# A change to a kernel

A Trainium2 kernel in raw Bass. Each change is traced through the code before it is run; then its result is given, and at the end why.

## The inputs

The reference program's inputs, by name, type and shape:

~~~text
L0_attn_x: float32 [4, 2048, 256]
L0_attn_in_proj_w: float32 [256, 768]
L0_attn_in_proj_b: float32 [768]
L0_attn_out_proj_w: float32 [256, 256]
L0_attn_out_proj_b: float32 [256]
L0_attn_freqs: float32 [2, 3]
L0_attn_mlp_w1: float32 [2, 7, 64]
L0_attn_mlp_b1: float32 [2, 64]
L0_attn_mlp_w2: float32 [2, 64, 64]
L0_attn_mlp_b2: float32 [2, 64]
L0_attn_mlp_w3: float32 [2, 64, 256]
L0_attn_mlp_b3: float32 [2, 256]
L0_attn_decay: float32 [2, 256]
L0_attn_conv_w: float32 [2, 3, 1, 256]
L0_attn_conv_b: float32 [2, 256]
L0_attn_gate_w: float32 [2, 256, 256]
L0_attn_gate_b: float32 [2, 256]
L0_ffn_fast_b: float32 [16, 16]
L0_ffn_w_fc: float32 [1024, 256]
L0_ffn_w_proj: float32 [256, 1024]
L0_ffn_u: float32 [1024, 16]
L0_ffn_v: float32 [16, 256]
L0_ffn_gate: float32 []
~~~

## The kernel

This version passes the check below. Parts that the changes do not touch are left out, as marked.

~~~python
from contextlib import ExitStack
import concourse.bass as bass
from concourse import mybir
F32 = mybir.dt.float32
F32R = mybir.dt.float32r
I32 = mybir.dt.int32
ALU = mybir.AluOpType
ACT = mybir.ActivationFunctionType
AX = mybir.AxisListType
P = 128
B, L, D = 4, 2048, 256
KT = D // P
HID, RANK = 1024, 16
HT = HID // P
ORDERS, FO, EMB = 2, 64, 3
CH = 512
TT = CH // P
CPB = L // CH
NCH = B * CPB
NA = L // P
BW = 64
SIDES = P // BW
# ... lines 23 to 31 left out
GC = 8
PAIR = GC // SIDES // SIDES
GROUPS = ORDERS * D // GC
# ... lines 35 to 40 left out
TIME_ROW = 64
KEPT = NCH // ORDERS + 1
FIRST_KEPT = NCH - KEPT
GATES = NCH - KEPT
PARTS = 4
HALF = PARTS * RANK
def setup_stage(nc, hbm, ident, bv_row, flag, V, GC1, Wv, Win, Wgate, eps, half, load_x, load_taps, norm, tern, ranks, fscale, stored):
    (in_w, in_b, out_b, freqs, w1, b1, w2, b2, w3, b3, decay, gate_w, fast_b, w_fc, w_proj, u, v, gate,
     filters, fc_t, u_t, v_t, proj_t, scales) = hbm
    with ExitStack() as ctx:
        def sb(name, shape, dt=F32):
            return ctx.enter_context(nc.sbuf_tensor(name, shape, dt))
        def sem(name):
            return ctx.enter_context(nc.semaphore(name))
        Vf = V[:, :, :, :].rearrange("p c n a -> p (c n a)")
        Gf = GC1[:, :, :, :].rearrange("p c n a -> p (c n a)")
        hT = Vf[:, 0:4 * L].rearrange("p (w j) -> p w j", w=4)
        fc_nat = Vf[:, 8192:10240].rearrange("p (m d) -> p m d", m=HT)
        fc_tern = Vf[:, 10240:12288].rearrange("p (m d) -> p m d", m=HT)
        pr_nat = Vf[:, 12288:14336].rearrange("p (k h) -> p k h", k=KT)
        pr_tern = Vf[:, 14336:16384].rearrange("p (k h) -> p k h", k=KT)
        warm = hT[:, 3, 0:CH]
        t = Gf[:, 0:L]
        jint = Gf[:, L:2 * L].bitcast(I32)
        enc = Gf[:, 2 * L:3 * L]
        rnd = Gf[0:TIME_ROW, 3 * L:4 * L]
        h1, h2 = Gf[:, 4 * L:5 * L], Gf[:, 5 * L:6 * L]
# ... lines 68 to 78 stand in the diff
        b1s = sb("b1s", [ORDERS * FO, 1])
        b2s = sb("b2s", [ORDERS * FO, 1])
        b3s = sb("b3s", [P, ORDERS * KT])
        dec = sb("dec", [P, ORDERS * KT])
        ndec = sb("ndec", [P, ORDERS * KT])
        zpad = sb("zpad", [P, 4, BW - 1])
        ones = sb("ones", [P, P])
        table = sb("sin_table", [P, 1])
        junk = Gf[:, L:5 * L].rearrange("p (w j) -> p w j", w=4)
        win_f = sb("win_f", [P, KT, ORDERS * D])
        srow = sb("scale_row", [P, D])
        gw_f = sb("gw_f", [P, ORDERS * KT, D])
        us = sb("us", [P, HT, RANK])
        vs = sb("vs", [RANK, D])
        fbT = sb("fbT", [RANK, RANK])
        gcol = sb("gcol", [P, 1])
        fsc = fscale
        finv = sb("finv", [P, HT])
        vrank = sb("vstack", [P, KT, PARTS, RANK], F32R)
# ... lines 98 to 100 left out
        diag = sb("diag", [P, KT, P])
        peaks = sb("peaks", [P, 2, 4])
        reach = sb("reach", [1, 1 + GROUPS])
        pair_reach = sb("pair_reach", [1, ORDERS, SIDES * SIDES, GROUPS // ORDERS])
        ps = ctx.enter_context(nc.psum_tensor("ps_setup", [P, 8, 512], F32))
        lower, upper = (ps[:, i:i + 4, :].rearrange("p a b -> p (a b)") for i in (0, 4))
        rank_in, filter_in, proj_in = sem("rank_in"), sem("filter_in"), sem("proj_in")
        fc_in, down_in = sem("fc_nat_in"), sem("down_nat_in")
# ... lines 109 to 126 stand in the diff
        @block.sync
        def _(sp):
            def load(dst, src, s):
                sp.dma_start(dst, src).then_inc(s, 16)
            sp.wait_ge(zeros_ready, 1)
            for o in range(ORDERS):
                load(freq[32 * o:32 * o + 2 * EMB, :],
                     bass.AP(freqs.tensor, o * EMB, [[0, 2], [1, EMB], [1, 1]]), freq_in)
            sp.wait_ge(zeros_ready, 4)
            for o in range(ORDERS):
                load(w1s[32 * o:32 * o + 2 * EMB, o * FO:(o + 1) * FO], w1[o, 0:2 * EMB, :], layer1_in)
            load(w1s[TIME_ROW:TIME_ROW + 1, :].rearrange("p (o f) -> p o f", o=ORDERS),
                 bass.AP(w1.tensor, 2 * EMB * FO, [[1, 1], [(2 * EMB + 1) * FO, ORDERS], [1, FO]]), layer1_in)
            load(b1s[:, :], bass.AP(b1.tensor, 0, [[1, ORDERS * FO], [1, 1]]), layer1_in)
            load(b2s[:, :], bass.AP(b2.tensor, 0, [[1, ORDERS * FO], [1, 1]]), filter_in)
# ... lines 142 to 152 stand in the diff
            load(Wv[:, :, :], rows_in[:, :, 0:D], proj_in)
            for side in range(SIDES):
                load(bv_row[side * BW:(side + 1) * BW, :].rearrange("p (h c) -> p h c", h=KT),
                     bass.AP(in_b.tensor, side * BW, [[0, BW], [P, KT], [1, BW]]), proj_in)
            load_taps(sp)
            rows = filters.rearrange("(w p) j -> p w j", p=P)
            sp.wait_ge(pad_ready, 1)
            load(rows[:, 0:KT, L:PADDED], zpad[:, 0:KT, :], small_stored)
# ... lines 161 to 168 stand in the diff
                    load(by_input[:, k, :, at:at + L], hT[:, w, :], stored)
# ... lines 170 to 184 stand in the diff
        @block.gpsimd
# ... lines 186 to 194 stand in the diff
                               pattern=[[-1, P]], channel_multiplier=1).then_inc(ident_ready, 1)
            pool.memset(eps[:, :], 1e-5).then_inc(eps_ready, 1)
            pool.memset(half[:, :], -0.5).then_inc(eps_ready, 1)
# ... lines 198 to 203 stand in the diff
            pool.tensor_tensor(Wgate[1][:, :, :], gw_f[:, :, :], Wgate[0][:, :, :].bitcast(F32), ALU.subtract)
        @block.vector
        def _(dve):
            steps = [0]
            def link(ins):
                steps[0] += 1
                ins.then_inc(dve_step, 1)
# ... lines 211 to 231 stand in the diff
                dve.scalar_tensor_tensor(out=turns[:, cols], in0=rnd[:, cols], scalar=ROUND, in1=turns[:, cols],
                                         op0=ALU.subtract, op1=ALU.subtract).then_inc(angle_ready, 1)
            dve.wait_ge(filter_in, 16 * FILTER_LOADS)
# ... lines 235 to 243 stand in the diff
                link(last)
                for i in range(m):
                    last = dve.scalar_tensor_tensor(out=tern[:, i, :], in0=nat[:, i, :], scalar=th[:, i:i + 1],
                                                    in1=tern[:, i, :], op0=ALU.is_gt, op1=ALU.subtract)
                last.then_inc(tern_ready, 1)
            def thresholds(nat, sc, th, m, width):
                link(dve.tensor_reduce(sc[:, :], nat, AX.X, ALU.add, apply_absolute_value=True))
# ... lines 251 to 317 stand in the diff
            for j in range(4):
# ... lines 319 to 356 stand in the diff
            pe.wait_ge(filter_in, 16 * FILTER_LOADS)
# ... lines 358 to 400 stand in the diff
    eng.sem_inc(passed, 1)
def split_mm(pe, out, w, x, start, stop, **more):
    pe.matmul(out, w[0], x[0], start=start, stop=False, **more)
    pe.matmul(out, w[1], x[0], start=False, stop=False, **more)
    return pe.matmul(out, w[0], x[1], start=False, stop=stop, **more)
def norm_steps(xt, norms, eps, half, x_loaded, stat_done, aggr_done, rstd_step, xn_ready, dve_passed, pool_passed):
    stats, mv, ve, rs, nt = norms[:, :, 0:6], norms[:, :, 6:8], norms[:, :, 8], norms[:, :, 9], norms[:, :, 10]
    def statistics(dve, c, c0, first=False):
        if not first:
            dve.wait_ge(xn_ready, c)
        dve.wait_ge(x_loaded[c0 % 2], (c - c0 % 2) * 8 + 16)
        for i in range(TT):
            dve.bn_stats(stats[:, i, :], xt[c0 % 2][:, i, :]).then_inc(stat_done, 1)
        for i in range(TT):
            wait_alone(dve, stat_done, 4 * c + i + 1, dve_passed)
            dve.bn_aggr(mv[:, i, :], stats[:, i, :]).then_inc(aggr_done, 1)
    def rstd(pool, c, first=False):
# ... lines 418 to 421 left out
        pool.tensor_tensor(ve, mv[:, :, 1], eps[:, :], ALU.add).then_inc(rstd_step, 1)
# ... lines 423 to 425 left out
        pool.tensor_tensor(nt, rs, rs, ALU.mult).then_inc(rstd_step, 1)
        pool.wait_ge(rstd_step, r + 3)
        pool.tensor_tensor(nt, nt, ve, ALU.mult).then_inc(rstd_step, 1)
        wait_alone(pool, rstd_step, r + 4, pool_passed)
        pool.tensor_scalar(nt, nt, -0.5, 1.5, ALU.mult, ALU.add).then_inc(rstd_step, 1)
        pool.wait_ge(rstd_step, r + 5)
        pool.tensor_tensor(rs, rs, nt, ALU.mult).then_inc(rstd_step, 1)
# ... lines 433 to 441 left out
def project_stage(nc, x, xnT_hbm, gc2_hbm, ident, bv_row, V, GC1, Wv, Win, Wgate, eps, xt, x_loaded, xn_ready, norm, taps, bias_in, gc2_saved, xn, xcs, load_ahead, stored):
    with ExitStack() as ctx:
        def sb(name, shape, dt=F32):
            return ctx.enter_context(nc.sbuf_tensor(name, shape, dt))
        def sem(name):
            return ctx.enter_context(nc.semaphore(name))
        statistics, rstd, normalise = norm
        xnT = sb("xnT", [P, KT, CH])
        ctrl = [sb(f"ctrl{i}", [P, 4, CH + 2]) for i in range(2)]
        table = sb("table", [P, 1])
        xc = sb("xc", [P, 4, CH])
# ... lines 453 to 497 left out
        def _(sp):
            sp.sem_inc(gc2_saved, 16)
            def load_x(c, c0):
                sp.dma_start(xt[c0 % 2][:, :, :], x_tile(x, c)).then_inc(x_loaded[c0 % 2], 16)
            def step(s, s0):
# ... lines 503 to 520 left out
                if back:
                    wait_alone(sp, gc_done, 4 * s + 4, sp_passed)
                    sp.dma_start(gc2_hbm[bass.ds(s - 1, 1)].rearrange("c p k t -> (c p) k t"), xc[:, KT:2 * KT, :]).then_inc(gc2_saved, 16)
            steps(sp, step)
        @block.gpsimd
        def _(pool):
# ... lines 527 to 532 left out
        def _(dve):
# ... lines 534 to 605 left out
        def _(act):
            act.activation(table[:, :], eps[:, 0:1], ACT.Sigmoid)
            act.wait_ge(bias_in, 16 * 11)
            def step(s, s0):
# ... lines 610 to 615 left out
                def first_tap(c):
                    if back:
                        act.wait_ge(halo_done, 4 * s + c + 1)
                        act.activation(mixed(c), tapped(ctrl[1 - par], c, 0), ACT.Identity, bias=kb[:, c:c + 1],
                                       scale=kw[:, c, 0:1]).then_inc(tap0_done, 1)
                def high(c):
                    if back:
                        act.wait_ge(xc_ready, 4 * s + c + 1)
                        act.activation(blocks(xcs[c // KT][0][:, c % KT, :]), mixed(c), ACT.Copy).then_inc(xc_hi_done, 1)
# ... lines 625 to 668 left out
        def _(pe):
# ... lines 670 to 736 left out
def position(p):
    return (FIRST_KEPT + p) % NCH
def channels(m, g):
    return m * (GPI * PAIR) + g * PAIR
def mix_stage(nc, xf_saved, gc2_saved, x, filters, v_t, proj_t, xnT_hbm, xf_hbm, out_b, scales, flag, V, GC1, T, tern, ranks, zs, zhi, fscale, xm, T_loaded, w_in, first_in, xn_loaded, load_T, load_tokens,
              out, load_gates, load_sum, load_wo, ident, splits, gc2, sums, yg, gc2_loaded, sum_loaded, wo_in):
    with ExitStack() as ctx:
        def sb(name, shape, dt=F32):
            return ctx.enter_context(nc.sbuf_tensor(name, shape, dt))
        def sem(name):
            return ctx.enter_context(nc.semaphore(name))
        wproj = sb("wproj", [P, HT, D], F32R)
        vrank = sb("vrank", [P, KT, PARTS, RANK], F32R)
# ... lines 750 to 752 left out
        srow = sb("srow", [P, D])
# ... lines 754 to 758 left out
        py = [ctx.enter_context(nc.psum_tensor(f"py{i}", [P, SIDES, 2 * PAIR, B, NB], F32)) for i in range(2)]
# ... lines 760 to 774 left out
        sq_done, r_hi_done = sem("sq_done"), sem("r_hi_done")
        r_split = sem("r_split")
# ... lines 777 to 782 left out
        out_tiles = out.rearrange("n (q i p) d -> (n q) p i d", i=TT, p=P)
# ... lines 784 to 786 left out
        out_mm, out_ready = sem("out_mm"), sem("out_ready")
        out_saved = [sem(f"out_saved{i}") for i in range(KEPT)]
# ... lines 789 to 792 left out
        kept = GC1[:, :, :, :].rearrange("p c n a -> p (c n a)")[:, 0:KEPT * TT * D].rearrange("p (c i d) -> p c i d", i=TT, d=D)
# ... lines 794 to 805 left out
        def _(sp):
# ... lines 807 to 810 left out
            def loads(order, far):
                def body(m, it, first):
                    for g in range(GPI):
                        G = it * GPI + g
                        def load(buf, A0, count, s):
                            load_T(sp, buf, order, channels(m, g), A0, count, s)
# ... lines 817 to 827 left out
                        if far:
                            if first and g == 0:
                                sp.wait_ge(T_loaded[1], 16 * SIDES)
                            wait_alone(sp, group_mm, G + 2, sp_passed)
                            for j in range(FARS):
                                load(T[1 - g % 2], NEAR + MID + NEAR * j, NEAR, far_loaded)
                                wait_alone(sp, far_used, G * FARS + (j + 1), sp_passed)
                if order == 0:
                    lagging(sp, order, body)
                    return
                for m in range(ITERS):
                    body(m, m + ITERS, False)
# ... lines 840 to 845 stand in the diff
                piece = m * KT + g // KT - 1
                if g % KT and 0 <= piece < GATES * KT:
                    load_gates(sp, piece // KT, (piece % KT,))
            def gates(p):
                wait_alone(sp, yg_ready, p - GATES + 3, sp_passed)
                load_gates(sp, p)
            def stages(far):
                for order in range(ORDERS):
                    loads(order, far)
                for p in range(GATES, NCH):
                    gates(p)
                    if p >= KEPT:
                        wait_alone(sp, out_saved[p - KEPT], 16, sp_passed)
# ... lines 859 to 864 left out
        def _(pool):
# ... lines 866 to 868 left out
            def load_xb(it, first=False, kept=False):
# ... lines 870 to 877 left out
                pool.tensor_tensor(buf, buf, bo_row[:, :].unsqueeze(1).broadcast_to([P, TT, D]), ALU.add).then_inc(xb_biased, 1)
# ... lines 879 to 882 left out
            pool.dma_start(srow[:, :], bass.AP(scales.tensor, 0, [[0, P], [1, D]])).then_inc(srow_in, 16)
# ... lines 884 to 899 left out
            load_xb(FIRST_KEPT, kept=True)
# ... lines 901 to 903 left out
            load_xb(FIRST_KEPT + 1, kept=True)
            with pool.Fori(FIRST_KEPT // 2 + 1, NCH // 2 - 1) as pair:
                for i in range(2):
                    c = pair * 2 + (1 + i)
# ... lines 908 to 918 stand in the diff
                dve.memset(rows[HALF:P, :].bitcast(F32), 0.0).then_inc(rest_zero, 1)
# ... lines 920 to 926 stand in the diff
            dve.sem_inc(out_ready, 2)
            dve.sem_inc(out_mm, 2)
            dve.wait_ge(srow_in, 16)
            def scale(it):
                dve.wait_ge(proj_mm, it * HT + HT + 2)
                dve.tensor_tensor(pp[:, :, :], pp[:, :, :], srow[:, :].unsqueeze(1).broadcast_to([P, TT, D]), ALU.mult).then_inc(scaled, 1)
            def add(it, buf):
                dve.wait_ge(scaled, it + 1)
                dve.wait_ge(xb_biased, it + 1)
                dve.tensor_tensor(buf, pp[:, :, :], buf, ALU.add).then_inc(xf_ready, 1)
            def square(it, m):
                j = m % 2
                dve.wait_ge(relu_done, it * HT + (m + 3))
                dve.tensor_tensor(r[j][:, :], r[j][:, :], r[j][:, :], ALU.mult).then_inc(sq_done, 1)
            def low(it, m):
                j = m % 2
                dve.wait_ge(r_hi_done, it * HT + (m + 1))
                dve.tensor_tensor(r_lo[j][:, :], r[j][:, :], r_hi[j][:, :].bitcast(F32), ALU.subtract).then_inc(r_split, 1)
            def rank_rows(it):
                dve.wait_ge(z_hi_done, it + 1)
                dve.tensor_tensor(zs[0:HALF, :], zbank, zhi.bitcast(F32), ALU.subtract).then_inc(z_ready, 1)
            def blocks(rows):
                return rows.rearrange("p k (t j) -> p k t j", j=BW)
            def gated(p):
                dve.wait_ge(yT_mm, p + 1)
                dve.wait_ge(gc2_loaded[p % GATES], (p // GATES + 1) * (16 * KT))
                dve.tensor_tensor(blocks(yg[p % 2]), pT[p % 2].rearrange("p t k j -> p k t j"), blocks(gc2[p % GATES]), ALU.mult).then_inc(yg_ready, 1)
            def yg_low(p):
                dve.wait_ge(yg_hi_done, p + 1)
                dve.tensor_tensor(ygs[p % 2][1], yg[p % 2], ygs[p % 2][0].bitcast(F32), ALU.subtract).then_inc(yg_split, 1)
            def summed(p):
# ... lines 958 to 961 left out
                else:
                    dve.wait_ge(sum_loaded[p - KEPT], 16 * KT)
                dve.tensor_tensor(buf, po[p % 2], buf, ALU.add).then_inc(out_ready, 1)
            def body(order, m, it, first):
# ... lines 966 to 969 left out
                for g in range(GPI):
                    G = it * GPI + g
                    closing = g == 0 and not first
                    out = Vs[:, :, bass.ds(channels(m, g), PAIR), :]
                    y = py[g % 2][:, :, 0:PAIR, :, :].rearrange("p r l n a -> p r l (n a)")
                    dve.wait_ge(group_mm, G + 3)
                    if order == 0:
                        dve.tensor_tensor(out, y, Gs[:, :, bass.ds(channels(m, g), PAIR), :], ALU.mult).then_inc(y_out, 1)
                    else:
                        dve.tensor_copy(out, y).then_inc(y_out, 1)
                    square(it, 2 * g)
                    if closing:
                        scale(it - 1)
                    low(it, 2 * g)
                    if closing:
                        add(it - 1, kept_sum(m) if order else xb[:, :, :])
                    square(it, 2 * g + 1)
                    if last and g == 1:
                        dve.wait_ge(wo_hi_ready, 1)
                        dve.tensor_tensor(wos[1][:, :, :], wo, wos[0][:, :, :].bitcast(F32), ALU.subtract).then_inc(wo_split, 1)
                    if g < GPI - 1:
                        low(it, 2 * g + 1)
            for order in range(ORDERS):
                lagging(dve, order, lambda m, it, first: body(order, m, it, first), True)
# ... lines 994 to 1007 left out
        def _(act):
            act.dma_start(vrank[:, :, :, :].bitcast(F32), v_t).then_inc(vrank_in, 16)
            act.dma_start(wproj[:, :, :].bitcast(F32), proj_t).then_inc(w_in[2], 16)
            act.sem_inc(relu_done, 2)
            def window(order, m, it, g):
# ... lines 1013 to 1016 left out
                act.activation(vwin[g % 2][:, :, :, :, :].rearrange("p b l n a -> p b l (n a)"),
                               Vs[:, :, bass.ds(channels(m, g), PAIR), :], ACT.Copy).then_inc(window_done, 1)
            act.wait_ge(mask_ready, 1)
            def rank_high(it):
                act.wait_ge(z_mm, it + 1)
                act.activation(zhi, zbank, ACT.Identity, scale=lowmask[:, :]).then_inc(z_hi_done, 1)
            def activate(it, m, last=False):
# ... lines 1024 to 1026 left out
                act.activation(r[j][:, :], pf[:, j, :], ACT.Relu, scale=fscale[:, m:m + 1]).then_inc(relu_done, 1)
# ... lines 1028 to 1031 left out
                act.activation(r_hi[j][:, :], r[j][:, :], ACT.Copy).then_inc(r_hi_done, 1)
            def body(order, m, it, last):
                for g in range(GPI):
# ... lines 1035 to 1041 left out
                    if last and order == ORDERS - 1 and g == 0:
                        act.wait_ge(wo_in, 16 * KT)
                        act.wait_ge(fc_mm, (NCH - 1) * HT + HT)
                        act.activation(wos[0][:, :, :], wo, ACT.Copy).then_inc(wo_hi_ready, 1)
# ... lines 1046 to 1048 left out
            for order in range(ORDERS):
                with act.Fori(0, ITERS - 1) as m:
                    body(order, m, m + ITERS * order, False)
                body(order, ITERS - 1, ITERS * order + ITERS - 1, True)
            def high(c, i):
                act.wait_ge(yg_ready, c + 3)
                act.wait_ge(out_mm, c + 1)
                act.activation(ygs[i][0], yg[i], ACT.Copy).then_inc(yg_hi_done, 1)
# ... lines 1057 to 1065 stand in the diff
            pe.sem_inc(proj_mm, 2)
            pe.sem_inc(xf_ready, 1)
            tail = pe.value_load(flag[0:1, 0:1], min_val=0, max_val=1)
            def tokens(even, part, k):
# ... lines 1070 to 1110 left out
            def mixed(order, far):
                def body(m, it, first):
                    for g in range(GPI):
                        G = it * GPI + g
                        def conv(tile, l, A0, count):
                            for A in range(A0, A0 + count):
                                j = A - A0 if order else A0 + count - 1 - A
                                for side in range(SIDES):
                                    rows = slice(side * BW, (side + 1) * BW)
# ... lines 1120 to 1157 left out
            def projected(p):
                i = p % 2
                pe.wait_ge(yg_split, p + 1)
                pe.wait_ge(out_ready, p + 1)
# ... lines 1162 to 1187 left out
def conv_ffn_kernel(nc, x, in_w, in_b, out_w, out_b, freqs, w1, b1, w2, b2, w3, b3, decay, conv_w, conv_b,
                    gate_w, gate_b, fast_b, w_fc, w_proj, u, v, gate, out):
    filters = nc.dram_tensor("filters", [ORDERS * D, PADDED], F32).ap()
    fc_t = nc.dram_tensor("fc_t", [P, KT * HID], F32).ap()
    u_t = nc.dram_tensor("u_t", [HALF, HID], F32).ap()
    v_t = nc.dram_tensor("v_t", [P, KT, PARTS, RANK], F32).ap()
# ... lines 1194 to 1198 left out
    with ExitStack() as ctx:
        def sb(name, shape, dt=F32):
            return ctx.enter_context(nc.sbuf_tensor(name, shape, dt))
        ident = sb("ident", [P, P])
# ... lines 1203 to 1220 left out
        gc2_saved = ctx.enter_context(nc.semaphore("gc2_saved"))
        with ExitStack() as weights:
            xt = [lead[:, i * TT * D:(i + 1) * TT * D].rearrange("p (i d) -> p i d", i=TT) for i in range(2)]
            Wv = lead[:, 2 * TT * D:2 * TT * D + KT * D].rearrange("p (k d) -> p k d", k=KT)
            Win = [split_a[:, part, :].rearrange("p (k c) -> p k c", k=KT) for part in range(2)]
            xn = [split_b[:, part, :].rearrange("p (k t) -> p k t", k=KT) for part in range(2)]
            xcs = [[xm[:, o, part, :, :] for part in range(2)] for o in range(ORDERS)]
            Wgate = [weights.enter_context(nc.sbuf_tensor(f"wgate_{part}", [P, ORDERS * KT, D], F32R)) for part in ("hi", "lo")]
# ... lines 1229 to 1254 left out
            def load_x(sp):
                for i in range(2):
                    sp.dma_start(xt[i][:, :, :], x_tile(x, i)).then_inc(x_loaded[i], 16)
# ... lines 1258 to 1271 left out
        sums = [Gf[:, j * slot:(j + 1) * slot].rearrange("p (i d) -> p i d", i=TT) for j in range(KEPT)]
# ... lines 1273 to 1278 left out
        def load_gates(sp, p, halves=range(KT)):
# ... lines 1280 to 1310 left out
~~~

## The check

Each version is built for the chip and then run in the instruction-level simulator with its race detector on. The run must end, and the outputs must be finite and agree with the reference within bounds. A version can fail by a data race, a semaphore race, a deadlock, NaN or inf, wrong values, a read of memory that it has not written, or a refusal by the build. The simulator fills memory that was never written with NaN and refuses most reads of bytes that still belong to an earlier tile.

## Change 1, to the kernel above

~~~diff
--- before.py
+++ after.py
@@ -68,11 +68,11 @@
         projT = Gf[:, 6 * L:7 * L]
         ustack = Gf[:, 7 * L:7 * L + HT * HALF].bitcast(F32R).rearrange("p (m s r) -> p m s r", m=HT, r=RANK)
         uscaled = Gf[:, 7 * L + HID:7 * L + HID + HT * RANK].rearrange("p (m r) -> p m r", m=HT)
-        prow = sb("prow", [TIME_ROW, 1], I32)
-        prow_f = sb("prow_f", [TIME_ROW, 1])
-        quarter = sb("quarter", [TIME_ROW, 3])
-        phase = sb("phase", [TIME_ROW, 1])
-        freq = sb("freq", [TIME_ROW, 1])
+        prow = sb("prow", [P, 1], I32)
+        prow_f = sb("prow_f", [P, 1])
+        quarter = sb("quarter", [P, 4])
+        phase = sb("phase", [P, 1])
+        freq = sb("freq", [P, 1])
         w1s = sb("w1s", [P, ORDERS * FO])
         w2s = sb("w2s", [ORDERS * FO, ORDERS * FO])
         w3s = sb("w3s", [ORDERS * FO, ORDERS, D])
@@ -109,18 +109,18 @@
         freq_in, layer1_in, small_stored = sem("freq_in"), sem("layer1_in"), sem("small_stored")
         FREQ_LOADS, RANK_LOADS, LAYER1_LOADS, FILTER_LOADS, PROJ_LOADS = 2, 4, 4, 7, 5
         zeros_ready, ident_zero, ident_ready, iota_ready = sem("zeros_ready"), sem("ident_zero"), sem("ident_ready"), sem("iota_ready")
-        row_ready, warm_ready, rest_ready = sem("row_ready"), sem("warm_ready"), sem("rest_ready")
-        vrank_lo_done = sem("vrank_lo_done")
+        row_ready, warm_ready = sem("row_ready"), sem("warm_ready")
+        TILES = (0, 2, 1, 3)
         dve_step = sem("dve_step")
-        t_ready, t_row_ready, angle_ready, enc_ready = sem("t_ready"), sem("t_row_ready"), sem("angle_ready"), sem("enc_ready")
+        t_ready, turns_ready, angle_ready, enc_ready = sem("t_ready"), sem("turns_ready"), sem("angle_ready"), sem("enc_ready")
         pad_ready, ndec_ready, win_ready, h_ready = sem("pad_ready"), sem("ndec_ready"), sem("win_ready"), sem("h_ready")
-        l1_mm, l2_mm, l3_mm = sem("l1_mm"), sem("l2_mm"), sem("l3_mm")
+        l1_mm, l2_mm, l3_mm = sem("l1_mm"), sem("l2_mm"), [sem(f"l3_mm{w}") for w in range(4)]
         h1_ready, h2_ready = sem("h1_ready"), sem("h2_ready")
         m1_mm, vrank_hi_done, ustack_ready, uT_mm, ranks_ready = sem("m1_mm"), sem("vrank_hi_done"), sem("ustack_ready"), sem("uT_mm"), sem("ranks_ready")
         tern_ready, ternT_mm, ternT_ready = sem("tern_ready"), sem("ternT_mm"), sem("ternT_ready")
         projT_mm, proj_ready, srow_mm, diag_ready = sem("projT_mm"), sem("proj_ready"), sem("srow_mm"), sem("diag_ready")
         peak_ready, peakT_mm, srow_ready = sem("peak_ready"), sem("peakT_mm"), sem("srow_ready")
-        hi_ready, eps_ready = sem("hi_ready"), sem("eps_ready")
+        hi_ready, eps_ready, vrank_ready = sem("hi_ready"), sem("eps_ready"), sem("vrank_ready")
         statistics, rstd, normalise = norm
         ctx.enter_context(nc.allow_non_contiguous_dma(reason="a few small vectors, one value a partition"))
         block = ctx.enter_context(nc.Block())
@@ -142,11 +142,11 @@
             for o in range(ORDERS):
                 rows = slice(o * FO, (o + 1) * FO)
                 load(w2s[rows, rows], w2[o], filter_in)
+            load_x(sp)
             load(dec[:, :], bass.AP(decay.tensor, 0, [[1, P], [P, ORDERS * KT]]), filter_in)
             for o in range(ORDERS):
                 load(w3s[o * FO:(o + 1) * FO, o, :], w3[o], filter_in)
             load(b3s[:, :], bass.AP(b3.tensor, 0, [[1, P], [P, ORDERS * KT]]), filter_in)
-            load_x(sp)
             rows_in = in_w.rearrange("(k p) c -> p k c", p=P)
             load(win_f[:, :, :], rows_in[:, :, D:3 * D], proj_in)
             load(gw_f[:, :, :], gate_w.rearrange("o (k p) c -> p (o k) c", p=P), proj_in)
@@ -161,8 +161,8 @@
             load(rows[:, KT:2 * KT, 0:BW - 1], zpad[:, KT:2 * KT, :], small_stored)
             by_input = filters[0:D].rearrange("(x k l) j -> x k l j", k=KT, l=PAIR)
             by_output = filters[D:2 * D].rearrange("(k g s l) j -> k g s l j", k=KT, s=SIDES, l=PAIR)
-            for w in range(4):
-                sp.wait_ge(h_ready, w + 1)
+            for n, w in enumerate(TILES):
+                sp.wait_ge(h_ready, 2 * n + 2)
                 at = 0 if w < KT else BW - 1
                 o, k = w // KT, w % KT
                 if o == 0:
@@ -170,15 +170,15 @@
                 else:
                     for side in range(SIDES):
                         load(by_output[k, :, side, :, at:at + L], hT[side * BW:(side + 1) * BW, w, :], stored)
-            sp.wait_ge(ustack_ready, 2)
-            load(v_t, vrank[:, :, :, :].bitcast(F32), small_stored)
             sp.wait_ge(ternT_ready, 1)
             load(fc_t, tern.bitcast(F32), stored)
+            sp.wait_ge(vrank_ready, 1)
+            load(v_t, vrank[:, :, :, :].bitcast(F32), small_stored)
             sp.wait_ge(srow_ready, 1)
             load(scales, srow[0:1, :], small_stored)
             sp.wait_ge(ranks_ready, 1)
             load(u_t, ranks.bitcast(F32), stored)
-            sp.wait_ge(proj_ready, 1)
+            sp.wait_ge(proj_ready, 2)
             load(proj_t, projT.rearrange("p (m d) -> p m d", m=HT), stored)
             sp.wait_ge(small_stored, 16 * 4)
             sp.wait_ge(proj_in, 16 * PROJ_LOADS)
@@ -186,9 +186,6 @@
         def _(pool):
             pool.iota(prow[:, :], [[0, 1]], base=0, channel_multiplier=1).then_inc(row_ready, 1)
             pool.iota(jint, [[1, L]], base=0, channel_multiplier=0).then_inc(iota_ready, 1)
-            pool.wait_ge(iota_ready, 1)
-            pool.memset(enc[TIME_ROW:P, :], 0.0).then_inc(rest_ready, 1)
-            pool.wait_ge(rest_ready, 1)
             pool.memset(ident[:, :], 0.0).then_inc(ident_zero, 1)
             pool.wait_ge(ident_zero, 1)
             pool.affine_select(out=ident[:, :], in_=ident[:, :], compare_op=ALU.not_equal, fill=1.0, base=0,
@@ -198,6 +195,9 @@
             pool.wait_ge(eps_ready, 2)
             rstd(pool, 0, True)
             normalise(pool, 0, 0)
+            pool.wait_ge(proj_in, 16 * PROJ_LOADS)
+            pool.tensor_copy(Win[0][:, :, :], win_f[:, :, :]).then_inc(hi_ready, 1)
+            pool.tensor_copy(Wgate[0][:, :, :], gw_f[:, :, :]).then_inc(hi_ready, 1)
             pool.wait_ge(hi_ready, 1)
             pool.tensor_tensor(Win[1][:, :, :], win_f[:, :, :], Win[0][:, :, :].bitcast(F32), ALU.subtract)
             pool.wait_ge(hi_ready, 2)
@@ -211,21 +211,22 @@
                 dve.wait_ge(dve_step, steps[0])
             for buf in (freq[:, :], w1s[:, :], w2s[:, :], w3s[:, :, :]):
                 dve.memset(buf, 0.0).then_inc(zeros_ready, 1)
+            dve.wait_ge(zeros_ready, 1)
+            dve.memset(freq[TIME_ROW:TIME_ROW + 1, :], 1.0)
             dve.memset(ones[:, :], 1.0).then_inc(warm_ready, 1)
             dve.memset(warm, 0.0).then_inc(warm_ready, 1)
             dve.memset(zpad[:, :, :], 0.0).then_inc(pad_ready, 1)
             dve.wait_ge(row_ready, 1)
             link(dve.tensor_copy(prow_f[:, :], prow[:, :]))
-            for i, (first, turn) in enumerate(((EMB, 0.25), (32, -0.25), (32 + EMB, 0.25))):
+            for i, (first, turn) in enumerate(((EMB, 0.25), (32, -0.25), (32 + EMB, 0.25), (TIME_ROW, -0.25))):
                 last = dve.tensor_scalar(quarter[:, i:i + 1], prow_f[:, :], float(first), turn, ALU.is_ge, ALU.mult)
             link(last)
             link(dve.tensor_reduce(phase[:, :], quarter[:, :], AX.X, ALU.add))
-            dve.wait_ge(iota_ready, 1)
-            dve.tensor_scalar(t, jint, 1.0 / (L - 1), None, ALU.mult).then_inc(t_ready, 1)
             dve.wait_ge(t_ready, 1)
             dve.wait_ge(freq_in, 16 * FREQ_LOADS)
+            dve.tensor_scalar(enc, t, freq[:, :], phase[:, :], ALU.mult, ALU.add).then_inc(turns_ready, 1)
+            dve.wait_ge(turns_ready, 1)
             turns = enc[0:TIME_ROW, :]
-            link(dve.tensor_scalar(turns, t[0:TIME_ROW, :], freq[:, :], phase[:, :], ALU.mult, ALU.add))
             for h in range(2):
                 cols = slice(h * L // 2, (h + 1) * L // 2)
                 link(dve.tensor_scalar(rnd[:, cols], turns[:, cols], ROUND, None, ALU.add))
@@ -235,9 +236,6 @@
             link(dve.tensor_scalar(ndec[:, :], dec[:, :], -1.0, None, ALU.mult))
             link(dve.tensor_tensor(ndec[:, :], ndec[:, :], dec[:, :], ALU.min))
             dve.tensor_scalar(ndec[:, :], ndec[:, :], float(L), None, ALU.mult).then_inc(ndec_ready, 1)
-            dve.wait_ge(vrank_hi_done, 1)
-            dve.scalar_tensor_tensor(out=vrank[:, :, PARTS - 1, :], in0=ps[:, 4, 0:KT * RANK].rearrange("p (k r) -> p k r", k=KT), scalar=gcol[:, :],
-                                     in1=vrank[:, :, 0, :].bitcast(F32), op0=ALU.mult, op1=ALU.subtract).then_inc(ustack_ready, 1)
             def ternary(nat, tern, th, m):
                 for i in range(m):
                     last = dve.tensor_scalar(tern[:, i, :], nat[:, i, :], th[:, m + i:m + i + 1], None, ALU.is_lt)
@@ -251,67 +249,79 @@
                 link(dve.tensor_scalar(sc[:, :], sc[:, :], 1.0 / width, 1e-5, ALU.mult, ALU.max))
                 dve.tensor_scalar(th[:, 0:m], sc[:, :], 0.5, None, ALU.mult)
                 link(dve.tensor_scalar(th[:, m:2 * m], sc[:, :], -0.5, None, ALU.mult))
-            def filter_tile(w):
-                dve.wait_ge(win_ready, w + 1)
-                dve.wait_ge(l3_mm, w + 1)
-                features = (upper, lower)[w % 2]
-                dve.scalar_tensor_tensor(out=hT[:, w, :], in0=features[:, ::-1] if w < KT else features,
-                                         scalar=b3s[:, w:w + 1], in1=hT[:, w, :], op0=ALU.add, op1=ALU.mult).then_inc(h_ready, 1)
-                dve.wait_ge(h_ready, w + 1)
+            def filter_tile(n):
+                w = TILES[n]
+                features = (upper, lower)[w // KT]
+                for f in range(2):
+                    cols = slice(f * L // 2, (f + 1) * L // 2)
+                    kept = slice((1 - f) * L // 2, (2 - f) * L // 2) if w < KT else cols
+                    dve.wait_ge(win_ready, 2 * n + f + 1)
+                    dve.wait_ge(l3_mm[w], f + 1)
+                    dve.scalar_tensor_tensor(out=hT[:, w, kept], in0=features[:, cols][:, ::-1] if w < KT else features[:, cols],
+                                             scalar=b3s[:, w:w + 1], in1=hT[:, w, kept], op0=ALU.add, op1=ALU.mult).then_inc(h_ready, 1)
+            def near_peak(n):
+                w = TILES[n]
+                dve.wait_ge(h_ready, 2 * n + 2)
                 part = hT[:, w, L - FAR_FROM:L - MID_FROM] if w < KT else hT[:, w, MID_FROM:FAR_FROM]
                 dve.tensor_reduce(peaks[:, 0, w:w + 1], part, AX.X, ALU.max, apply_absolute_value=True).then_inc(peak_ready, 1)
+            statistics(dve, 0, 0, True)
             dve.wait_ge(fc_in, 16)
             thresholds(fc_nat, fsc, fth, HT, D)
             ternary(fc_nat, fc_tern, fth, HT)
-            statistics(dve, 0, 0, True)
-            filter_tile(0)
-            filter_tile(1)
             dve.wait_ge(rank_in, 16 * RANK_LOADS)
             link(dve.reciprocal(finv[:, :], fsc[:, :]))
             link(dve.tensor_tensor(uscaled, us[:, :, :], finv[:, :].unsqueeze(2).broadcast_to([P, HT, RANK]), ALU.mult))
             link(dve.tensor_copy(ustack, uscaled.unsqueeze(2).broadcast_to([P, HT, PARTS, RANK])))
             dve.tensor_tensor(ustack[:, :, 1, :], uscaled, ustack[:, :, 0, :].bitcast(F32), ALU.subtract).then_inc(ustack_ready, 1)
+            filter_tile(0)
+            filter_tile(1)
+            near_peak(0)
             filter_tile(2)
+            near_peak(1)
             filter_tile(3)
+            near_peak(2)
+            near_peak(3)
             dve.wait_ge(down_in, 16)
             thresholds(pr_nat, psc, pth, KT, HID)
             dve.wait_ge(ident_ready, 1)
             for k in range(KT):
                 last = dve.tensor_scalar(diag[:, k, :], ident[:, :], psc[:, k:k + 1], None, ALU.mult)
             last.then_inc(diag_ready, 1)
+            dve.wait_ge(vrank_hi_done, 1)
+            dve.scalar_tensor_tensor(out=vrank[:, :, PARTS - 1, :], in0=ps[:, 6, 0:KT * RANK].rearrange("p (k r) -> p k r", k=KT), scalar=gcol[:, :],
+                                     in1=vrank[:, :, 0, :].bitcast(F32), op0=ALU.mult, op1=ALU.subtract).then_inc(vrank_ready, 1)
             ternary(pr_nat, pr_tern, pth, KT)
             dve.wait_ge(srow_mm, 1)
-            dve.tensor_copy(srow[:, :], ps[:, 6, 0:D]).then_inc(srow_ready, 1)
+            dve.tensor_copy(srow[:, :], ps[:, 7, 0:D]).then_inc(srow_ready, 1)
             dve.wait_ge(peak_ready, 8)
             dve.tensor_tensor(peaks[:, 0, :], peaks[:, 0, :], peaks[:, 1, :], ALU.max).then_inc(peak_ready, 1)
+            dve.wait_ge(projT_mm, 1)
+            dve.tensor_copy(projT[:, L // 2:L], lower[:, L // 2:L]).then_inc(proj_ready, 1)
             dve.wait_ge(peakT_mm, 1)
-            link(dve.tensor_reduce(reach[:, 0:1], ps[0:1, 5, :], AX.X, ALU.max))
+            link(dve.tensor_reduce(reach[:, 0:1], ps[0:1, 7, :], AX.X, ALU.max))
             link(dve.tensor_reduce(pair_reach[:, :, :, :].rearrange("p o t g -> p (o t g)"),
-                                   ps[0:1, 4, :].rearrange("p (x l) -> p x l", l=PAIR), AX.X, ALU.max))
+                                   ps[0:1, 6, :].rearrange("p (x l) -> p x l", l=PAIR), AX.X, ALU.max))
             link(dve.tensor_reduce(reach[:, 1:1 + GROUPS].rearrange("p (o g) -> p o g", o=ORDERS),
                                    pair_reach[:, :, :, :].rearrange("p o t g -> p o g t"), AX.X, ALU.max))
             link(dve.tensor_scalar(reach[:, :], reach[:, :], LEAST_NORMAL, None, ALU.is_ge))
             dve.tensor_copy(flag[:, :], reach[:, :])
         @block.scalar
         def _(act):
+            act.wait_ge(zeros_ready, 4)
             act.dma_start(fc_nat, w_fc.rearrange("(m p) d -> p m d", p=P)).then_inc(fc_in, 16)
+            act.wait_ge(warm_ready, 1)
+            act.activation(table[:, :], ones[:, 0:1], ACT.Sin)
+            act.wait_ge(iota_ready, 1)
+            act.activation(t, jint, ACT.Copy, scale=1.0 / (L - 1)).then_inc(t_ready, 1)
+            act.dma_start(pr_nat, w_proj.rearrange("(k p) h -> p k h", p=P)).then_inc(down_in, 16)
+            act.dma_start(us[:, :, :], u.rearrange("(m p) r -> p m r", p=P)).then_inc(rank_in, 16)
             act.dma_start(vs[:, :], v).then_inc(rank_in, 16)
             act.dma_start(fbT[:, :], fast_b.rearrange("i j -> j i")).then_inc(rank_in, 16)
             act.dma_start(gcol[:, :], bass.AP(gate.tensor, 0, [[0, P], [1, 1]])).then_inc(rank_in, 16)
-            act.dma_start(pr_nat, w_proj.rearrange("(k p) h -> p k h", p=P)).then_inc(down_in, 16)
-            act.dma_start(us[:, :, :], u.rearrange("(m p) r -> p m r", p=P)).then_inc(rank_in, 16)
-            act.wait_ge(warm_ready, 1)
-            act.activation(table[:, :], ones[:, 0:1], ACT.Sin)
-            act.wait_ge(t_ready, 1)
-            act.wait_ge(rest_ready, 1)
-            act.activation(enc[TIME_ROW:TIME_ROW + 1, :], t[TIME_ROW:TIME_ROW + 1, :], ACT.Copy).then_inc(t_row_ready, 1)
             for h in range(2):
                 cols = slice(h * L // 2, (h + 1) * L // 2)
                 act.wait_ge(angle_ready, h + 1)
                 act.activation(enc[0:TIME_ROW, cols], enc[0:TIME_ROW, cols], ACT.Sin, scale=-TWO_PI).then_inc(enc_ready, 1)
-            act.wait_ge(m1_mm, 1)
-            act.activation(vrank[:, :, :, :], ps[:, 4, 0:KT * RANK].rearrange("p (k r) -> p k r", k=KT).unsqueeze(2).broadcast_to([P, KT, PARTS, RANK]),
-                           ACT.Identity, scale=gcol[:, :]).then_inc(vrank_hi_done, 1)
             for j in range(4):
                 act.wait_ge(l1_mm, j + 1)
                 act.activation(h1[:, j * 512:j * 512 + 512], ps[:, j, :], ACT.Gelu, bias=b1s[:, :]).then_inc(h1_ready, 1)
@@ -319,38 +329,37 @@
                 act.wait_ge(l2_mm, j + 1)
                 act.activation(h2[:, j * 512:j * 512 + 512], ps[:, j, :], ACT.Gelu, bias=b2s[:, :]).then_inc(h2_ready, 1)
             act.wait_ge(ndec_ready, 1)
-            for w in range(4):
-                act.activation(hT[:, w, :], t[:, ::-1] if w < KT else t, ACT.Exp, scale=ndec[:, w:w + 1]).then_inc(win_ready, 1)
-            act.wait_ge(proj_in, 16 * PROJ_LOADS)
-            act.activation(Win[0][:, :, :], win_f[:, :, :], ACT.Copy).then_inc(hi_ready, 1)
-            act.activation(Wgate[0][:, :, :], gw_f[:, :, :], ACT.Copy).then_inc(hi_ready, 1)
-            def far_sum(w):
+            for w in TILES:
+                time = t[:, ::-1] if w < KT else t
+                for f in range(2):
+                    half_ = 1 - f if w < KT else f
+                    kept = slice(half_ * L // 2, (half_ + 1) * L // 2)
+                    act.activation(hT[:, w, kept], time[:, kept], ACT.Exp, scale=ndec[:, w:w + 1]).then_inc(win_ready, 1)
+            def far_sum(n):
+                w = TILES[n]
                 part = hT[:, w, 0:L - FAR_FROM] if w < KT else hT[:, w, FAR_FROM:L]
-                act.wait_ge(h_ready, w + 1)
+                act.wait_ge(h_ready, 2 * n + 2)
                 act.activation(junk[:, w, 0:L - FAR_FROM], part, ACT.Abs, accum_out=peaks[:, 1, w:w + 1]).then_inc(peak_ready, 1)
             far_sum(0)
             far_sum(1)
             act.wait_ge(ternT_mm, 1)
             act.activation(tern, upper, ACT.Copy).then_inc(ternT_ready, 1)
+            act.wait_ge(m1_mm, 1)
+            act.activation(vrank[:, :, :, :], ps[:, 6, 0:KT * RANK].rearrange("p (k r) -> p k r", k=KT).unsqueeze(2).broadcast_to([P, KT, PARTS, RANK]),
+                           ACT.Identity, scale=gcol[:, :]).then_inc(vrank_hi_done, 1)
             far_sum(2)
-            far_sum(3)
             act.wait_ge(uT_mm, 1)
             act.activation(ranks, upper[0:HALF, 0:HID], ACT.Copy).then_inc(ranks_ready, 1)
+            far_sum(3)
             act.wait_ge(projT_mm, 1)
-            act.activation(projT, lower, ACT.Copy).then_inc(proj_ready, 1)
+            act.activation(projT[:, 0:L // 2], lower[:, 0:L // 2], ACT.Copy).then_inc(proj_ready, 1)
         @block.tensor
         def _(pe):
             pe.wait_ge(warm_ready, 2)
-            for _ in range(2):
-                pe.matmul(ps[:, 7, :], ones[:, :], warm, start=True, stop=True)
-            pe.wait_ge(rank_in, 16 * RANK_LOADS)
-            for k in range(KT):
-                last = pe.matmul(ps[:, 4, k * RANK:(k + 1) * RANK], vs[:, k * P:(k + 1) * P], fbT[:, :], start=True, stop=True)
-            last.then_inc(m1_mm, 1)
-            for _ in range(2):
+            for _ in range(6):
                 pe.matmul(ps[:, 7, :], ones[:, :], warm, start=True, stop=True)
             pe.wait_ge(layer1_in, 16 * LAYER1_LOADS)
-            pe.wait_ge(t_row_ready, 1)
+            pe.wait_ge(turns_ready, 1)
             for j in range(4):
                 pe.wait_ge(enc_ready, j // 2 + 1)
                 pe.matmul(ps[:, j, :], w1s[:, :], enc[:, j * 512:j * 512 + 512], start=True, stop=True).then_inc(l1_mm, 1)
@@ -358,43 +367,52 @@
             for j in range(4):
                 pe.wait_ge(h1_ready, j + 1)
                 pe.matmul(ps[:, j, :], w2s[:, :], h1[:, j * 512:j * 512 + 512], start=True, stop=True).then_inc(l2_mm, 1)
-            pe.wait_ge(ustack_ready, 1)
-            for w in range(4):
-                if w >= 2:
-                    pe.wait_ge(h_ready, w - 1)
+            def layer3(w, j):
                 o, c = w // KT, w % KT
+                rows = slice(o * FO, (o + 1) * FO)
+                out = pe.matmul(ps[:, 4 * (1 - o) + j, :], w3s[rows, o, c * P:(c + 1) * P], h2[rows, j * 512:j * 512 + 512], start=True, stop=True)
+                if j % 2:
+                    out.then_inc(l3_mm[w], 1)
+            for j in range(4):
+                pe.wait_ge(h2_ready, j + 1)
+                layer3(0, j)
+                layer3(2, j)
+            for n, w in enumerate((1, 3)):
                 for j in range(4):
-                    if w == 0:
-                        pe.wait_ge(h2_ready, j + 1)
-                    last = pe.matmul(ps[:, 4 * (1 - w % 2) + j, :], w3s[:, o, c * P:(c + 1) * P], h2[:, j * 512:j * 512 + 512],
-                                     start=True, stop=True)
-                last.then_inc(l3_mm, 1)
+                    if j % 2 == 0:
+                        pe.wait_ge(h_ready, 2 * n + j // 2 + 1)
+                    layer3(w, j)
             pe.wait_ge(ident_ready, 1)
             pe.wait_ge(tern_ready, 1)
-            pe.wait_ge(h_ready, 3)
+            pe.wait_ge(h_ready, 6)
             for k in range(KT):
                 for m in range(HT):
                     last = pe.transpose(ps[:, 4 + 2 * k + m // 4, (m % 4) * P:(m % 4 + 1) * P], fc_tern[:, m, k * P:(k + 1) * P], ident[:, :])
             last.then_inc(ternT_mm, 1)
-            pe.wait_ge(ustack_ready, 2)
+            pe.wait_ge(rank_in, 16 * RANK_LOADS)
+            pe.wait_ge(ustack_ready, 1)
             pe.wait_ge(ternT_ready, 1)
+            for k in range(KT):
+                last = pe.matmul(ps[:, 6, k * RANK:(k + 1) * RANK], vs[:, k * P:(k + 1) * P], fbT[:, :], start=True, stop=True)
+            last.then_inc(m1_mm, 1)
             for m in range(HT):
                 last = pe.transpose(upper[0:HALF, m * P:(m + 1) * P], ustack[:, m, :, :].bitcast(F32).rearrange("p s r -> p (s r)"), ident[:, :])
             last.then_inc(uT_mm, 1)
             pe.wait_ge(diag_ready, 1)
-            pe.matmul(ps[:, 6, 0:D], ones[:, :], diag[:, :, :].rearrange("p k c -> p (k c)"), start=True, stop=True).then_inc(srow_mm, 1)
+            pe.matmul(ps[:, 7, 0:D], ones[:, :], diag[:, :, :].rearrange("p k c -> p (k c)"), start=True, stop=True).then_inc(srow_mm, 1)
             pe.wait_ge(tern_ready, 2)
-            pe.wait_ge(h_ready, 4)
+            pe.wait_ge(h_ready, 8)
             for m in range(HT):
                 for k in range(KT):
                     last = pe.transpose(ps[:, m // 2, (m % 2) * D + k * P:(m % 2) * D + (k + 1) * P],
                                         pr_tern[:, k, m * P:(m + 1) * P], ident[:, :])
             last.then_inc(projT_mm, 1)
-            pe.wait_ge(ranks_ready, 1)
+            pe.wait_ge(vrank_ready, 1)
+            pe.wait_ge(srow_ready, 1)
             pe.wait_ge(peak_ready, 9)
             for i in range(2):
                 for w in range(4):
-                    last = pe.transpose(ps[0:1, 4 + i, w * P:(w + 1) * P], peaks[:, i, w:w + 1], ident[:, :])
+                    last = pe.transpose(ps[0:1, 6 + i, w * P:(w + 1) * P], peaks[:, i, w:w + 1], ident[:, :])
             last.then_inc(peakT_mm, 1)
 def wait_alone(eng, sem, value, passed):
     eng.wait_ge(sem, value)
@@ -840,6 +858,7 @@
             def ahead(m, g):
                 if m == 0 and g == GPI - 1:
                     sp.wait_ge(y_out, GROUPS // ORDERS + 2)
+                    sp.wait_ge(gc2_saved, 16 * NCH + 16)
                 if m == 2 and g == 0:
                     sp.wait_ge(xf_saved, 16 * FIRST_KEPT)
                     load_wo(sp, wo)
@@ -908,11 +927,6 @@
                     advance(c, i)
                     load_xb(c, kept=True)
             load_xb(NCH - 1, kept=True)
-            for p in range(NCH):
-                pool.wait_ge(out_ready, p + 3)
-                pool.dma_start(out_tiles[position(p)], sums[p % KEPT]).then_inc(out_saved[p % KEPT], 16)
-            for j in range(KEPT):
-                pool.wait_ge(out_saved[j], 16 * ((NCH - 1 - j) // KEPT + 1))
         @block.vector
         def _(dve):
             for rows in (ranks, zs):
@@ -920,7 +934,6 @@
             dve.memset(lowmask[:, :], 0.0).then_inc(mask_zero, 1)
             dve.wait_ge(mask_zero, 1)
             dve.memset(lowmask[2 * RANK:3 * RANK, :], 1.0).then_inc(mask_ready, 1)
-            dve.wait_ge(gc2_saved, 16 * NCH + 16)
             dve.sem_inc(y_out, 2)
             dve.sem_inc(r_split, 2)
             dve.sem_inc(yg_ready, 2)
@@ -1057,9 +1070,16 @@
             act.wait_ge(fc_mm, NCH * HT + HT)
             high(0, 0)
             high(1, 1)
-            with act.Fori(1, NCH // 2) as m:
-                for i in range(2):
-                    high(m * 2 + i, i)
+            def store(p):
+                act.wait_ge(out_ready, p + 3)
+                act.dma_start(out_tiles[position(p)], sums[p % KEPT]).then_inc(out_saved[p % KEPT], 16)
+            for p in range(2, NCH):
+                high(p, p % 2)
+                store(p - 2)
+            for p in (NCH - 2, NCH - 1):
+                store(p)
+            for j in range(KEPT):
+                act.wait_ge(out_saved[j], 16 * ((NCH - 1 - j) // KEPT + 1))
         @block.tensor
         def _(pe):
             pe.sem_inc(fc_mm, HT)
~~~

### Trace

1. The hunks in order.
- `prow`, `prow_f`, `quarter`, `phase`, `freq` grow to P rows, and `quarter` gains a fourth column.
- Semaphores: `rest_ready`, `t_row_ready` and `vrank_lo_done` go. `turns_ready`, `vrank_ready`, a list `l3_mm[w]` and `TILES = (0, 2, 1, 3)` come.
- sp: `load_x` comes earlier, stores follow TILES at `h_ready` 2n+2, `v_t` waits `vrank_ready`, and `proj_t` waits `proj_ready` 2.
- pool: the `enc` memset goes, and the `Win[0]`/`Wgate[0]` copies arrive.
- DVE: `freq` row 64 set to 1.0, `enc` over all rows, half-tile filters, vrank low part from bank 6, `srow` from bank 7, half of `projT`.
- act: writes `t`, DMAs reordered, half windows, vrank from bank 6.
- PE: six warm matmuls, layer 3 with K=64, m1 into bank 6, srow into bank 7, peaks into banks 6 and 7.
- Mix: the `gc2_saved` wait moves from DVE to sp `ahead`, and output stores move from pool to act.

2. Phase and enc. Do rows 64 and up keep their meaning? For p ≥ 64 the four terms are 0.25 − 0.25 + 0.25 − 0.25 = 0. `freq` row 64 is 1.0, so `enc[64]` = t. Rows 65 to 127 have freq 0 and phase 0, so they are 0, as the removed memset made them. Rows 3 to 31 keep 0.25 and rows 35 to 63 keep 0.25. The values close.

3. Who writes `freq` before the read? `memset(buf, 0.0)` gives `zeros_ready` 1 and both DVE and sp wait for it. The DMAs touch rows 0-5 and 32-37, while the 1.0 goes to row 64, which is disjoint. The 1.0 memset has no increment of its own, but the linked copy, quarter and phase steps come later on the strict-FIFO DVE queue, and DVE waits on their completions. `freq_in` 32 covers the two loads. Every row of `prow` is written by the iota, and `row_ready` is awaited.

4. `t` is now `act.activation(t, jint, ACT.Copy, scale=...)` after `iota_ready`. DVE waits `t_ready`. Act itself reads `t` in Exp much later: is that ordered? Act first waits `angle_ready`, which DVE posts after its own `t_ready` wait. It closes. PE waits `turns_ready` for row 64 and up, and `enc_ready` for the sine rows.

5. Pool. `pool.wait_ge(proj_in, 80)` covers `win_f` and `gw_f`. Sp issues those five loads before its `pad_ready` wait, so pool does not block them. `hi_ready` 1 and 2 are posted by the two copies and waited on before the subtractions. The operands are all SBUF, legal for GpSimd.

6. Layer 3 operands. For o=1, `w3s[64:128, ...]` and `h2[64:128, ...]` both start at partition 64, a legal row tile. K=64 omits only products with the other order's block, which `w3s` held as zero. Can two row tiles meet in a bank? w=0 goes to bank 4+j and w=2 to bank j. Neighbours are 4,0,5,1,6,2,7,3, never the same. w=1 then reuses 4-7 with the row tile of w=0, and w=3 reuses 0-3 with that of w=2. Bank j was freed by `h2_ready` j+1.

7. Counts. `l3_mm[w]` rises at j=1 and j=3, and `filter_tile` waits f+1 and reads banks 2f and 2f+1 of its half. `h_ready` runs w0: 1,2; w2: 3,4; w1: 5,6; w3: 7,8. PE for w=1 waits 1 at j=0 (banks 4,5 read) and 2 at j=2. PE for w=3 waits 3 and 4. That matches. Transposes into 4-7 wait 6, those into 0-3 wait 8.

8. Reversal. For w<2 and f=0, `kept` is the second half and the source is `features[:, 0:1024]` reversed: output 1024 takes feature 1023, and output 2047 takes feature 0. Act writes the same half with `half_ = 1 - f` and posts 2n+f+1. `near_peak` and `far_sum` use 2n+2 and column w, so the peak layout is unchanged.

9. Banks 4-7 afterwards. `ternT_ready` frees them. m1 goes to bank 6, uT to banks 4,5 and srow to bank 7. Act reads 6 after `m1_mm`. DVE reads 6 after `vrank_hi_done`, so the two readers do not meet. Final peaks into 6 and 7 wait `vrank_ready`, `srow_ready` and 9. Banks 4,5, read by the `ranks` copy, are not touched, so the removed `ranks_ready` wait is not needed. `reach` reads 7 (i=1) and `pair_reach` reads 6 (i=0), as 5 and 4 before. `projT`: act banks 0,1 and DVE banks 2,3, both after `projT_mm`, and sp waits for the sum 2.

10. Is there a cycle? DVE posts `ustack_ready` before the filter tiles, after waiting for `rank_in`. Act reaches m1 after `ternT_mm`, which needs `h_ready` 6 and `tern_ready` 1; `tern_ready` 1 precedes the tiles. DVE waits `vrank_hi_done` after `diag_ready` and the tiles. `peak_ready` 8 needs `far_sum(3)`, after `uT_mm` and `h_ready` 8. All precede. `small_stored` still has two pads, `v_t` and scales: 4.

11. Scratch. `junk` spans `jint`, `enc`, `rnd`, `h1`. All are consumed before layer 3 completes, and `far_sum` waits `h_ready`. `warm` lies in `hT[:, 3]`, overwritten by Exp after `l2_mm`, later than the warm matmuls, which the Trainium skill (TensorE) says complete in program order.

12. Stores on act. After `high(p)`, `store(p-2)` waits `out_ready` p+1, which is 2 initial plus p−1 sums: sum p−2 is done. For p=2 that is 3; last, `store(15)` waits 18 = 2+16. Could act starve DVE? Sum p−2 needs `projected(p-2)`, which needs `yg_hi_done` p−1, already posted. The DVE ordering lines are left out, but no printed wait needs `high(p+1)`. Sp waits `out_saved[0]` at p=9 after issuing its gates; `store(0)` follows `high(2)`. `sum_loaded` for 9 then follows. Final waits are 32 for j<7 and 16 for j=7,8, matching 16 stores.

13. `gc2_saved`. Total is 16 + 16·16 = 272 = `16 * NCH + 16`. The printed readers of `gc2_hbm` are gate loads. Pieces start at m=0, g=3 (g=1 gives −1), directly below the new wait, and `gates(p)` comes later on sp. RAW closes. The other role of the old wait was to hold group work until the last store had read `xc`. `y_out` 34 places `ahead` after order 0, so in order 0 nothing printed orders a mix tensor laid over `xc` with that store. The first offsets (wproj 8192 B, vrank 512 B) fall before `xc`, while `r`, `r_lo` and `vwin` are in left-out lines, as is any closing wait of the project stage. No collision is established.

14. Weighing. The setup rewrite closes in counts, banks and values. The riskiest new access is gate reading and `xc` reuse after the moved wait. The read is closed by `sp.wait_ge(gc2_saved, 16 * NCH + 16)`, and the reuse remains a possible race resting on unseen placement. A pass is the forecast.

Verdict before the run: it passes the check (chance of passing: 70 in 100).

### Result

The version failed with a data race.

~~~text
RaceCondition: Single-core race (core 0)
WRITE(r_lo0) without proper synchronization with prior op READ(xc) that updates gc2_saved to 272, but this WRITE only waited on gc2_saved >= 256. The prior op is SDMA packets on HWDGE queue of SP (qSPDynamicHW) engines 0,1,2,3,4,5,6,7,8,9,10,11,12,13,14,15 (#113 on engine 0).
Prior Instruction I-684 :  SP DMACopy out=[dt.float32@gc2_hbm_set+1966080:[[1024, 128], [1, 1024]]] in=[dt.float32@xc_set+1024:[[2048, 128], [1, 1024]]] queue=qSPDynamicHW mode=Copy oob_is_err=True cce_op=AluOpType.bypass single_packet=False ant_dge_precooked=True  update:S[gc2_saved]+=16
Current Instruction I-6635 : DVE TensorTensor wait:S[r_hi_done]>=1 out=[dt.float32r@r_lo0_set:[[512, 128], [1, 512]]] in=[dt.float32@r0_set:[[512, 128], [1, 512]], dt.float32@r_hi0_set:[[512, 128], [1, 512]]] op=AluOpType.subtract  update:S[r_split]++1
~~~

## Trying a fix

Step 13 names this fault: `r_lo0` is a tensor laid over `xc`. I-684 is the last store, taking `gc2_saved` from 256 to 272; I-6635 had only 256 behind it. DVE needs 272 again before its opening credits, which covers later writers better than a wait inside `low`.

~~~diff
--- before.py
+++ after.py
@@ -935,4 +935,5 @@
             dve.wait_ge(mask_zero, 1)
             dve.memset(lowmask[2 * RANK:3 * RANK, :], 1.0).then_inc(mask_ready, 1)
+            dve.wait_ge(gc2_saved, 16 * NCH + 16)
             dve.sem_inc(y_out, 2)
             dve.sem_inc(r_split, 2)
~~~

The wait stands where the passing kernel had it, so `r_lo0` and everything held by `y_out` or `r_split` again follow the last `xc` read. The count is 16 + 16 * 16 = 272, posted by the project stage, so no cycle arises. The sp wait in `ahead` stays and is harmless. The remaining risk is a fault hidden behind this one, chiefly in the output stores on act or the rearranged setup. Chance of passing: 85 in 100.

The patched version passed the check.

The run confirms that DVE's restored wait orders the reported pair and that nothing else fails the check; the patched version was not run on a chip. It gives up the moved `gc2_saved` wait: the opening credits are held although the reported write comes only at the first `low`, so more is ordered than that pair needs. The wait in `ahead`, after `y_out` 34, now adds nothing. The setup rewrite and the stores on act stay.

## Why change 1 failed

The deciding rule comes from the message and the Trainium skill's DMA page: only the full completion count shows that a DMA has finished, and a smaller count leaves the last store's read of `xc[:, KT:2 * KT, :]` open. Before the change, `dve.wait_ge(gc2_saved, 16 * NCH + 16)` stood ahead of all of DVE's group work and protected `low`. The race detector finds nothing that orders the pair, so on a chip chunk 15 of `gc2_hbm` could be stored corrupted.

The trace in hindsight. Step 13 went wrong at its close. It found that in order 0 "nothing printed orders a mix tensor laid over `xc` with that store", then ended with "No collision is established", and step 14 forecast a pass. The lost order was set aside because the placement is not printed.

The printed code argues otherwise. DVE reads no `gc2_hbm`; its gate operand is `gc2`, guarded by `gc2_loaded`. A DVE wait on the stores' completion therefore most plausibly guards `xc`, which they read. `xc` is local to the project `ExitStack`, while DVE writes mix scratch such as `r_lo` throughout order 0, long before `y_out` reaches 34. The patched version's pass bears out that the missing order was the fault. The value 272, the first gate piece at `g` = 3, and the sizes 8192 B and 512 B recount correctly.

To carry over. When a wait on a DMA's completion moves to another engine, check both ends of that DMA: the readers of its destination, and every engine that may overwrite its source, whether through the same tensor or through one laid over those bytes after a closed `ExitStack` frees them.
